# A change to a kernel

A Trainium2 kernel in Tile for eight cores. Each change is traced through the code before it is run; then its result is given, and at the end why.

## The inputs

From the reference program:

~~~python
kernel_name = 'mk_hybrid_d1_jaxref_r4_710573'
~~~

The reference program's inputs, by name, type and shape, before any split over the cores:

~~~text
L0_attn_a_x: bfloat16 [16, 512, 256]
L0_attn_a_in_proj_w: bfloat16 [256, 1024]
L0_attn_a_in_proj_b: bfloat16 [1024]
L0_attn_a_conv_w: bfloat16 [512, 1, 4]
L0_attn_a_conv_b: bfloat16 [512]
L0_attn_a_x_proj_w: bfloat16 [512, 544]
L0_attn_a_x_proj_b: bfloat16 [544]
L0_attn_a_dt_proj_w: bfloat16 [16, 512]
L0_attn_a_dt_proj_b: bfloat16 [512]
L0_attn_a_D: bfloat16 [512]
L0_attn_a_out_proj_w: bfloat16 [512, 256]
L0_attn_a_out_proj_b: bfloat16 [256]
L0_attn_b_w_q: bfloat16 [256, 256]
L0_attn_b_w_k: bfloat16 [256, 256]
L0_attn_b_w_v: bfloat16 [256, 256]
L0_ffn_Wr: bfloat16 [256, 8]
L0_ffn_W1: bfloat16 [8, 256, 1024]
L0_ffn_b1: bfloat16 [8, 1024]
L0_ffn_W2: bfloat16 [8, 1024, 256]
L0_ffn_b2: bfloat16 [8, 256]
~~~

## The kernel

This version passes the check below. Lines that stand in the diff are not repeated here, as marked.

~~~python
import concourse.bass as bass
from concourse import mybir
BF = mybir.dt.bfloat16
F32 = mybir.dt.float32
ALU = mybir.AluOpType
AF = mybir.ActivationFunctionType
AX = mybir.AxisListType
DM, DI, NS, T, NB = 256, 512, 16, 512, 2
E, H, CAP = 8, 1024, 80
EPS = 1e-5
BIG = 30000.0
def input_shard_spec():
    return {"L0_attn_a_x": (("core_a", "core_b", "hbm"), None, None)}
class K:
    turn = 0
    tags, sfx = ["mA", "mB"], "A"
    def __init__(self, tc, ins, out):
        self.tc, self.nc, self.ins, self.out = tc, tc.nc, {k: v[:] for k, v in ins.items()}, out[:]
    def mm(self, out, lhsT, rhs, start=True, stop=True):
        self.nc.tensor.matmul(out, lhsT, rhs, start=start, stop=stop, skip_group_check=True)
    def act(self, out, in_, func, **kw):
        self.nc.scalar.activation(out, in_, func, **kw)
    def ptag(self):
        self.turn += 1
        return self.tags[self.turn % len(self.tags)]
    def ps(self):
        return self.psum.tile([128, 512], F32, name="mm", tag=self.ptag())
    def psb(self):
# ... lines 29 to 39 stand in the diff
        A = "L0_attn_a_"
        ld = nc.sync.dma_start
        self.x_in = []
        for b in range(NB):
            self.x_in.append(self.big.tile([128, 2, 2, DM], BF, name=f"xin{b}"))
        def load_x(b, eng):
            src = ins[A + "x"][b].rearrange("(h p r) c -> p r h c", h=2, p=128, r=2)
# ... lines 47 to 60 stand in the diff
        nc.scalar.dma_start(out=rows[12:16, :], in_=ins[A + "x_proj_b"][32:544].rearrange("(r p) -> r p", p=128))
        nc.scalar.dma_start(out=rows[16:20, :], in_=ins[A + "dt_proj_b"].rearrange("(r p) -> r p", p=128))
        nc.scalar.dma_start(out=rows[20:24, :], in_=ins[A + "D"].rearrange("(r p) -> r p", p=128))
        nc.scalar.dma_start(out=rows[24:25, :], in_=ins[A + "x_proj_b"][0:128].rearrange("(r p) -> r p", p=128))
        load_x(1, nc.sync)
        self.w_xp = c.tile([128, 4, 544], BF, name="w_xp")
        ld(out=self.w_xp[:], in_=ins[A + "x_proj_w"].rearrange("(k p) n -> p k n", p=128))
        self.w_dt = c.tile([128, DI], BF, name="w_dt")
        nc.gpsimd.memset(self.w_dt[:], 0.0)
        ld(out=self.w_dt[0:16, :], in_=ins[A + "dt_proj_w"])
        self.bbp = c.tile([128, NS], BF, name="bbp")
        nc.gpsimd.memset(self.bbp[:], 0.0)
        ld(out=self.bbp[0:1, :], in_=ins[A + "x_proj_b"][16:32].rearrange("(o n) -> o n", o=1))
        self.nhalf = c.tile([128, 4], F32, name="nhalf")
        nc.gpsimd.memset(self.nhalf[:], -0.5)
        self.row0 = self.masked("row0", ALU.not_equal, 0, 0.0, 1.0, [[0, 128]])
        p = self.psb()
# ... lines 78 to 86 stand in the diff
                nc.gpsimd.tensor_scalar(self.cdiag[:, d, k, :], self.ident[:], cwf[:, d, k : k + 1], 0.0, ALU.mult, ALU.add)
    def setup2(self):
        nc, ins = self.nc, self.ins
        c = self.const
        A = "L0_attn_a_"
        ld = nc.sync.dma_start
        for d in range(4):
            nc.gpsimd.tensor_scalar(self.ddiag[:, d, :], self.ident[:], self.vec[:, 20 + d : 21 + d], 0.0, ALU.mult, ALU.add)
        self.w_out = c.tile([128, 4, DM], BF, name="w_out")
        ld(out=self.w_out[:], in_=ins[A + "out_proj_w"].rearrange("(k p) n -> p k n", p=128))
        self.opb = c.tile([128, DM], BF, name="opb")
        nc.gpsimd.memset(self.opb[:], 0.0)
# ... lines 99 to 111 stand in the diff
        self.w1 = self.big.tile([128, E, 2, H], BF, name="w1")
        for e in range(E):
            ld(out=self.w1[:, e], in_=ins["L0_ffn_W1"][e].rearrange("(k p) n -> p k n", p=128))
        self.lt = self.masked("lt", ALU.is_ge, 0, 0.0, 1.0, [[-1, 128]])
        self.le = self.masked("le", ALU.is_gt, 0, 0.0, 1.0, [[-1, 128]])
        self.ones = c.tile([128, 128], BF, name="ones")
# ... lines 118 to 128 stand in the diff
                for ck in range(2):
                    nc.tensor.transpose(p[:, dk * 256 + ck * 128 : dk * 256 + ck * 128 + 128], src[:, ck, dk * 128 : dk * 128 + 128], self.ident[:])
            nc.vector.tensor_copy(dst[:], p[:, 0:512].rearrange("p (a b) -> p a b", a=2))
        self.wqk = c.tile([128, 2, DM], BF, name="wqk")
        p = self.ps()
        for ck in range(2):
            for dk in range(2):
                self.mm(p[:, ck * 256 : ck * 256 + 256], wqT[:, dk, ck * 128 : ck * 128 + 128], wkT[:, dk, :], start=(ck == 0 and dk == 0), stop=(dk == 1))
        nc.vector.tensor_copy(self.wqk[:], p[:].rearrange("p (a b) -> p a b", a=2))
    def load_w2(self):
        self.w2 = []
        for e in range(E):
# ... lines 141 to 146 stand in the diff
        mv = pool.tile([128, 4, 2], F32, name="mv", tag="mv" + self.sfx)
        for j in range(4):
# ... lines 149 to 161 stand in the diff
                nc.tensor.transpose(p[:, cc * 512 + j * 128 : cc * 512 + j * 128 + 128], xn[:, j, cc * 128 : cc * 128 + 128], self.ident[:])
        xnT = pool.tile([128, 2, T], BF, name="xnT", tag="xnT" + self.sfx, bufs=1)
        nc.vector.tensor_copy(xnT[:], p[:].rearrange("p (a b) -> p a b", a=2))
        return xn, xnT
    def buf(self, b, name, shape, off):
        if b == 0:
            return self.w2p.tile(shape, BF, name=name + "0", offset=off)
        tag = "xcs1" if off == 16384 else name + "1"
        return self.mp.tile(shape, BF, name=name + "1", tag=tag)
    def mamba_a(self, b):
        nc = self.nc
        m = self.mp
        S = self.st[b]
        x = self.x_in[b][:].rearrange("p r h c -> p (r h) c")
        xn, xnT = self.ln(x, self.sp)
# ... lines 177 to 187 stand in the diff
            taps = [[(1, 0), (0, 1), (1, 1), (0, 2)], [(0, 1), (1, 1), (0, 2), (1, 2)]]
            for r in range(2):
# ... lines 190 to 200 stand in the diff
        S = self.st[b]
        xcs = S["xcs"]
        xcf = xcs[:].rearrange("p d r k -> p d (r k)")
        p = self.ps()
        for k in range(4):
            self.mm(p[:], self.w_xp[:, k, 0:128], xcf[:, k, :], start=k == 0, stop=k == 3)
        ds = m.tile([128, T], BF, name="ds", tag="ds")
        nc.vector.tensor_scalar(ds[:], p[:], self.vec[:, 24:25], None, ALU.add)
        p = self.ps()
        for j in range(4):
            for k in range(4):
                self.mm(p[:, j * 16 : j * 16 + 16], xcf[:, k, j * 128 : j * 128 + 128], self.w_xp[:, k, 16:32], start=(j == 0 and k == 0), stop=False)
            self.mm(p[:, j * 16 : j * 16 + 16], self.row0[:], self.bbp[:], start=False)
        Bt = m.tile([128, 4, NS], BF, name="Bt", tag="Bt")
        nc.vector.tensor_copy(Bt[:], p[:, 0:64].rearrange("p (a b) -> p a b", a=4))
        Bs = m.tile([128, 2], F32, name="Bs", tag="Bs")
        nc.vector.tensor_reduce(Bs[:], Bt[:, 0:2, :], AX.X, ALU.add)
        dB = self.buf(b, "dB", [128, 4, NS, 128], 0)
        for j in range(4):
            nc.gpsimd.affine_select(out=dB[:, j], in_=Bt[:, j, :].unsqueeze(2).to_broadcast([128, NS, 128]), pattern=[[0, NS], [-1, 128]], compare_op=ALU.is_equal, fill=0.0, base=0, channel_multiplier=1)
# ... lines 221 to 238 stand in the diff
        vT = m.tile([128, 2, 2, DI], BF, name="vT", tag="vT", bufs=2)
        dT = m.tile([128, 2, DI], BF, name="dT", tag="dT", bufs=2)
        for r in range(3):
            p = self.psb()
            for h in range(2):
                for d in range(4):
                    src = v[:, d, r, h * 128 : h * 128 + 128] if r < 2 else dl[:, d, 1, h * 128 : h * 128 + 128]
                    nc.tensor.transpose(p[:, h * 512 + d * 128 : h * 512 + d * 128 + 128], src, self.ident[:])
            dst = vT[:, r] if r < 2 else dT[:]
            nc.vector.tensor_copy(dst, p[:].rearrange("p (a b) -> p a b", a=2))
        S.update(dB=dB, dS=dS, u=u, dl=dl, vT=vT, dT=dT)
    def mamba_c(self, b):
        nc = self.nc
        m = self.mp
        S = self.st[b]
        x, sz, dB, dS, u, dl, vT, dT = (S[k] for k in ("x", "sz", "dB", "dS", "u", "dl", "vT", "dT"))
        yg = self.buf(b, "yg", [128, 4, T], 16384)
        for dp in range(2):
            ys = []
            lam = m.tile([128, 2, 256], F32, name="lam", tag="lam")
            nc.vector.tensor_tensor(lam[:], dl[:, dp * 2 : dp * 2 + 2, 0, 0:256], dl[:, dp * 2 : dp * 2 + 2, 1, 0:256], ALU.add)
            nc.vector.memset(lam[:, :, 0:1], BIG)
            a1 = m.tile([128, 2, 256], BF, name="a1", tag="a1")
            self.act(a1[:], lam[:], AF.Exp, scale=-1.0)
            for dd in range(2):
                d = dp * 2 + dd
                y = self.psum.tile([128, 2, 256], F32, name="y", tag="y")
                self.mm(y[:].rearrange("p a b -> p (a b)"), self.ddiag[:, d, :], u[:, d, :], start=True, stop=False)
                for h in range(2):
# ... lines 268 to 277 stand in the diff
                nc.gpsimd.tensor_tensor(W[:], ee[:], vbc, ALU.mult)
                for i in range(2):
                    n = np_ * 2 + i
                    if i == 0:
                        self.act(ap[:, :, 0, :], lam[:], AF.Exp, scale=-float(n + 1))
                        nc.gpsimd.tensor_tensor(ap[:, :, 1, :], ap[:, :, 0, :], a1[:], ALU.mult)
                    self.act(ae[:, :, i, :], dl[:, dp * 2 : dp * 2 + 2, 0, 1:257], AF.Exp, scale=-float(n + 1))
                for dd in range(2):
                    d = dp * 2 + dd
                    c = self.psum.tile([128, 2, 256], F32, name="c", tag="c")
                    for h in range(2):
                        self.mm(c[:, :, h * 128 : h * 128 + 128], vT[:, 1, h, d * 128 : d * 128 + 128], dB[:, 2 + h, np_ * 2 : np_ * 2 + 2, :], start=h == 0, stop=False)
# ... lines 290 to 309 stand in the diff
                for d in range(4):
# ... lines 311 to 336 stand in the diff
        p = self.ps()
        first = True
        for r in range(2):
            for h in range(2):
                j = r * 2 + h
                terms = []
                for r2 in range(2):
                    if h == 1:
                        terms.append((self.ones, r2 * 2))
                    terms.append((self.le if r2 < r else self.lt, r2 * 2 + h))
                for i, (msk, j2) in enumerate(terms):
# ... lines 348 to 420 stand in the diff
                j = jp * 2 + jj
# ... lines 422 to 427 stand in the diff
                j = r * 2 + h
                nh = h + 1
                p = self.ps()
                pv = p[:].rearrange("p (r h k) -> p r h k", r=2, h=2)
                for cc in range(2):
# ... lines 433 to 456 stand in the diff
        with self.tc.collective(replica_groups=[list(range(8))], shared_outs=[every[:]], sems=1) as cc:
            (recv,) = cc.sems
            inc = cc.remote_dma_broadcast_einops(every[:], fin[:].rearrange("p a b -> p (a b)"), remote_sem=recv, repeat="R p f -> S p R f")
            cc.wait_inc(recv, inc, acquire=[every[:]])
        dst = self.out.rearrange("(R b) (h p r) c -> b r h p R c", b=NB, h=2, p=128, r=2)
        src = every[:].rearrange("p R (r h c) -> r h p R c", r=2, h=2)
# ... lines 463 to 508 stand in the diff
~~~

## The check

Each version is built for the chip and then run in the instruction-level simulator with its race detector on. The run must end, and the outputs must be finite and agree with the reference within bounds. A version can fail by a data race, a semaphore race, a deadlock, NaN or inf, wrong values, a read of memory that it has not written, or a refusal by the build. The simulator fills memory that was never written with NaN and refuses most reads of bytes that still belong to an earlier tile. Tile gives a tile its slot at its first write; tiles of one tag take their slots in the order in which the code first writes them, while other ready work may be reordered; a deadlock over slots is found when the kernel is built.

## Change 1, to the kernel above

~~~diff
--- before.py
+++ after.py
@@ -29,11 +29,16 @@
         return self.psum.tile([128, 1024], BF, name="mmb", tag=self.ptag())
     def masked(self, name, cmp, base, fill_in, fill, pat, shape=None, cm=1, dt=BF, src=None):
         nc = self.nc
-        t = self.const.tile(shape or [128, 128], dt, name=name)
+        t = src
         if src is None:
+            t = self.last = self.const.tile(shape or [128, 128], dt, name=name)
             nc.gpsimd.memset(t[:], fill_in)
         nc.gpsimd.affine_select(out=t[:], in_=t[:], pattern=pat, compare_op=cmp, fill=fill, base=base, channel_multiplier=cm)
         return t
+    def ft(self, name, shape, off, dt=BF):
+        return self.fp.tile(shape, dt, name=name, offset=off)
+    def st_(self, name, shape, dt=F32):
+        return self.sp.tile(shape, dt, name=name, tag=name + self.sfx, bufs=1)
     def setup(self):
         nc, ins = self.nc, self.ins
         c = self.const
@@ -47,14 +52,14 @@
             for r in range(2):
                 eng.dma_start(out=self.x_in[b][:, r, :, :], in_=src[:, r, :, :])
         load_x(0, nc.sync)
-        rows = self.tmp.tile([128, 128], BF, name="rows")
+        rows = self.ft("rows", [128, 128], 12288)
         nc.gpsimd.memset(rows[:], 0.0)
         self.ident = self.masked("ident", ALU.not_equal, 0, 0.0, 1.0, [[-1, 128]])
-        cw = self.tmp.tile([128, 4, 4], BF, name="cw")
+        cw = self.ft("cw", [128, 4, 4], 12544)
         nc.scalar.dma_start(out=rows[0:8, :], in_=ins[A + "in_proj_b"].rearrange("(r p) -> r p", p=128))
         nc.scalar.dma_start(out=cw[:], in_=ins[A + "conv_w"].rearrange("(d p) o k -> p d (o k)", p=128))
         nc.scalar.dma_start(out=rows[8:12, :], in_=ins[A + "conv_b"].rearrange("(r p) -> r p", p=128))
-        self.w_in = self.tmp.tile([128, 2, 2 * DI], BF, name="w_in")
+        self.w_in = self.ft("w_in", [128, 2, 2 * DI], 0)
         win = ins[A + "in_proj_w"].rearrange("(k p) n -> p k n", p=128)
         ld(out=self.w_in[:, :, 0:512], in_=win[:, :, 0:512])
         ld(out=self.w_in[:, :, 512:1024], in_=win[:, :, 512:1024])
@@ -78,9 +83,9 @@
         nc.tensor.transpose(p[:, 0:128], rows[:], self.ident[:])
         self.vec = c.tile([128, 32], F32, name="vec")
         nc.vector.tensor_copy(self.vec[:], p[:, 0:32])
-        cwf = self.tmp.tile([128, 4, 4], F32, name="cwf")
+        cwf = self.ft("cwf", [128, 4, 4], 12576, F32)
         nc.vector.tensor_copy(cwf[:], cw[:])
-        self.cdiag = self.tmp.tile([128, 4, 4, 128], BF, name="cdiag")
+        self.cdiag = self.ft("cdiag", [128, 4, 4, 128], 4096)
         self.ddiag = c.tile([128, 4, 128], BF, name="ddiag")
         for d in range(4):
             for k in range(4):
@@ -99,13 +104,22 @@
         ld(out=self.opb[0:1, :], in_=ins[A + "out_proj_b"].rearrange("(o n) -> o n", o=1))
         self.w_r = c.tile([128, 2, E], BF, name="w_r")
         ld(out=self.w_r[:], in_=ins["L0_ffn_Wr"].rearrange("(k p) n -> p k n", p=128))
-        self.b1p = c.tile([128, E, 128], BF, name="b1p")
-        nc.gpsimd.memset(self.b1p[:], 0.0)
-        ld(out=self.b1p[0:8, :, :], in_=ins["L0_ffn_b1"].rearrange("e (k p) -> k e p", p=128))
-        self.b2p = c.tile([128, DM], BF, name="b2p")
-        nc.gpsimd.memset(self.b2p[:], 0.0)
-        ld(out=self.b2p[0:8, :], in_=ins["L0_ffn_b2"])
-        self.w_q, self.w_k = [self.tmp.tile([128, 2, DM], BF, name=f"w_{n}") for n in "qk"]
+        rows = self.ft("rowsB", [128, 128], 12800)
+        nc.gpsimd.memset(rows[:], 0.0)
+        ld(out=rows[0:64, :], in_=ins["L0_ffn_b1"].rearrange("e (k p) -> (e k) p", p=128))
+        for cc in range(2):
+            ld(out=rows[64 + 8 * cc : 72 + 8 * cc, :], in_=ins["L0_ffn_b2"][:, cc * 128 : cc * 128 + 128])
+        p = self.psb()
+        nc.tensor.transpose(p[:, 0:128], rows[:], self.ident[:])
+        self.b1 = c.tile([128, E, 8], F32, name="b1")
+        nc.vector.tensor_copy(self.b1[:], p[:, 0:64].rearrange("p (a b) -> p a b", a=E))
+        self.b1h = c.tile([128, E, 8], BF, name="b1h")
+        nc.vector.tensor_copy(self.b1h[:], p[:, 0:64].rearrange("p (a b) -> p a b", a=E))
+        self.nb1 = c.tile([128, E, 8], F32, name="nb1")
+        nc.vector.tensor_scalar(self.nb1[:], self.b1[:], -1.0, None, ALU.mult)
+        self.b2 = c.tile([128, 2, E], F32, name="b2")
+        nc.vector.tensor_copy(self.b2[:], p[:, 64:80].rearrange("p (a b) -> p a b", a=2))
+        self.w_q, self.w_k = [self.ft(f"w_{n}", [128, 2, DM], 8192 + 1024 * i) for i, n in enumerate("qk")]
         self.w_v = c.tile([128, 2, DM], BF, name="w_v")
         for n, t in zip("qkv", (self.w_q, self.w_k, self.w_v)):
             ld(out=t[:], in_=ins[f"L0_attn_b_w_{n}"].rearrange("(k p) n -> p k n", p=128))
@@ -118,11 +132,12 @@
         nc.gpsimd.memset(self.ones[:], 1.0)
         self.negl = self.masked("negl", ALU.is_ge, 0, 0.0, -1e9, [[-1, 128]])
         self.negs = self.masked("negs", ALU.is_gt, 0, 0.0, -1e9, [[-1, 128]])
-        self.ind = self.masked("ind", ALU.not_equal, 0, 0.0, 1.0, [[-1, 8], [0, CAP]], shape=[128, 8, CAP])
+        self.masked("emask", ALU.is_ge, 0, 1.0, 0.0, [[128, 5], [-CAP, E]], shape=[128, 5, E])
+        self.emask = self.masked("emask", ALU.is_ge, CAP - 1, 1.0, 0.0, [[-128, 5], [CAP, E]], shape=[128, 5, E], cm=-1, src=self.last)
         self.iota1 = c.tile([128, CAP], BF, name="iota1")
         nc.gpsimd.iota(self.iota1[:], pattern=[[1, CAP]], base=1, channel_multiplier=0, allow_small_or_imprecise_dtypes=True)
-        wqT = self.tmp.tile([128, 2, DM], BF, name="wqT")
-        wkT = self.tmp.tile([128, 2, DM], BF, name="wkT")
+        wqT = self.ft("wqT", [128, 2, DM], 10240)
+        wkT = self.ft("wkT", [128, 2, DM], 11264)
         for src, dst in ((self.w_q, wqT), (self.w_k, wkT)):
             p = self.psb()
             for dk in range(2):
@@ -141,6 +156,12 @@
             t = self.w2p.tile([128, 8, DM], BF, name=f"w2_{e}", offset=e * 4096)
             self.nc.sync.dma_start(out=t[:], in_=self.ins["L0_ffn_W2"][e].rearrange("(k p) n -> p k n", p=128))
             self.w2.append(t)
+        p = self.ps()
+        for e in range(E):
+            for cc in range(2):
+                for hc in range(4, 8):
+                    self.mm(p[:, cc * 8 + e : cc * 8 + e + 1], self.w2[e][:, hc, cc * 128 : cc * 128 + 128], self.b1h[:, e, hc : hc + 1], start=(e == 0 and cc == 0 and hc == 4), stop=hc == 7)
+        self.nc.vector.tensor_tensor(self.b2[:], self.b2[:], p[:, 0:16].rearrange("p (a b) -> p a b", a=2), ALU.add)
     def ln(self, x, pool):
         nc = self.nc
         st = pool.tile([128, 4, 6], F32, name="st", tag="st" + self.sfx)
@@ -149,13 +170,12 @@
             nc.vector.bn_stats(st[:, j, :], x[:, j, :])
             nc.vector.bn_aggr(mv[:, j, :], st[:, j, :])
         rs = pool.tile([128, 4], F32, name="rs", tag="rs" + self.sfx)
-        nc.vector.tensor_scalar(rs[:], mv[:, :, 1], EPS, None, ALU.add)
-        nc.gpsimd.tensor_tensor(rs[:], rs[:], self.nhalf[:], ALU.pow)
+        nc.gpsimd.tensor_scalar(rs[:], mv[:, :, 1], EPS, -0.5, ALU.add, ALU.pow)
         xn = pool.tile([128, 4, DM], BF, name="xn", tag="xn" + self.sfx, bufs=1)
         nm = pool.tile([128, 4], F32, name="nm", tag="nm" + self.sfx)
         nc.vector.scalar_tensor_tensor(nm[:], mv[:, :, 0], -1.0, rs[:], ALU.mult, ALU.mult)
         for j in range(4):
-            nc.gpsimd.tensor_scalar(xn[:, j, :], x[:, j, :], rs[:, j : j + 1], nm[:, j : j + 1], ALU.mult, ALU.add)
+            nc.vector.tensor_scalar(xn[:, j, :], x[:, j, :], rs[:, j : j + 1], nm[:, j : j + 1], ALU.mult, ALU.add)
         p = self.psb()
         for cc in range(2):
             for j in range(4):
@@ -177,11 +197,12 @@
         xcs = self.buf(b, "xcs", [128, 4, 2, 256], 16384)
         sz = self.buf(b, "sz", [128, 4, T], 20480)
         S.update(x=x, xcs=xcs, sz=sz)
+        yield
         for d in range(4):
             p = self.ps()
             for cc in range(2):
                 self.mm(p[:], self.w_in[:, cc, d * 128 : d * 128 + 128], xnT[:, cc, :], start=cc == 0, stop=cc == 1)
-            xp = self.rp.tile([128, 2, 258], BF, name="xp", tag="xp")
+            xp = self.mp.tile([128, 2, 258], BF, name="xp", tag="xp")
             nc.gpsimd.memset(xp[:, :, 0:2], 0.0)
             nc.vector.tensor_scalar(xp[:, :, 2:258], p[:].rearrange("p (a b) -> p a b", a=2), self.vec[:, d : d + 1], None, ALU.add)
             q = self.ps()
@@ -190,11 +211,13 @@
                 for k, (sr, off) in enumerate(taps[r]):
                     self.mm(q[:, r * 256 : r * 256 + 256], self.cdiag[:, d, k, :], xp[:, sr, off : off + 256], start=(r == 0 and k == 0), stop=k == 3)
             self.act(xcs[:, d, :, :], q[:].rearrange("p (a b) -> p a b", a=2), AF.Silu, bias=self.vec[:, 8 + d : 9 + d])
+            yield
         for d in range(4):
             p = self.ps()
             for cc in range(2):
                 self.mm(p[:], self.w_in[:, cc, 512 + d * 128 : 512 + d * 128 + 128], xnT[:, cc, :], start=cc == 0, stop=cc == 1)
             self.act(sz[:, d, :], p[:], AF.Silu, bias=self.vec[:, 4 + d : 5 + d])
+            yield
     def mamba_b(self, b):
         nc = self.nc
         m = self.mp
@@ -221,18 +244,21 @@
         dS = m.tile([128, 2, 128], BF, name="dS", tag="dS", bufs=2)
         for h in range(2):
             nc.vector.tensor_scalar(dS[:, h, :], self.ident[:], Bs[:, h : h + 1], None, ALU.mult)
+        yield
         u = self.buf(b, "u", [128, 4, T], 24576)
         for d in range(4):
             p = self.ps()
             for k in range(4):
                 self.mm(p[:], self.w_xp[:, k, 32 + d * 128 : 32 + d * 128 + 128], xcf[:, k, :], start=k == 0, stop=k == 3)
             self.act(u[:, d, :], p[:], AF.Identity, bias=self.vec[:, 12 + d : 13 + d])
+        yield
         dl = self.buf(b, "dl", [128, 4, 2, 258], 28672)
         nc.gpsimd.memset(dl[:, :, :, 256:258], 0.0)
         for d in range(4):
             p = self.ps()
             self.mm(p[:], self.w_dt[:, d * 128 : d * 128 + 128], ds[:])
             self.act(dl[:, d, :, 0:256], p[:].rearrange("p (a b) -> p a b", a=2), AF.Softplus, bias=self.vec[:, 16 + d : 17 + d])
+        yield
         v = self.buf(b, "v", [128, 4, 2, 256], 16384)
         for d in range(4):
             nc.vector.tensor_tensor(v[:, d], dl[:, d, :, 0:256], u[:, d, :].rearrange("p (a b) -> p a b", a=2), ALU.mult)
@@ -268,10 +294,10 @@
                     self.mm(y[:, 0, h * 128 : h * 128 + 128], vT[:, 0, h, d * 128 : d * 128 + 128], dS[:, h, :], start=False, stop=False)
                 ys.append(y)
             for np_ in range(NS // 2):
-                ap = self.rp.tile([128, 2, 2, 256], BF, name="ap", tag="ap", bufs=3)
-                ae = self.rp.tile([128, 2, 2, 256], BF, name="ae", tag="ae", bufs=3)
-                W = self.rp.tile([128, 2, 2, 256], BF, name="W", tag="W", bufs=3)
-                ee = self.rp.tile([128, 2, 2, 256], BF, name="ee", tag="ee")
+                ap = self.mp.tile([128, 2, 2, 256], BF, name="ap", tag="ap", bufs=3)
+                ae = self.mp.tile([128, 2, 2, 256], BF, name="ae", tag="ae", bufs=3)
+                W = self.mp.tile([128, 2, 2, 256], BF, name="W", tag="W", bufs=3)
+                ee = self.mp.tile([128, 2, 2, 256], BF, name="ee", tag="ee")
                 for i in range(2):
                     self.act(ee[:, i], dT[:, :, dp * 256 : dp * 256 + 256], AF.Exp, scale=-float(np_ * 2 + i + 1))
                 vbc = vT[:, 0, :, dp * 256 : dp * 256 + 256].unsqueeze(1).to_broadcast([128, 2, 2, 256])
@@ -290,20 +316,22 @@
                     for i in range(2):
                         for h in range(2):
                             self.mm(c[:, i, h * 128 : h * 128 + 128], W[:, i, h, dd * 128 : dd * 128 + 128], dB[:, h, np_ * 2 + i, :], start=False, stop=(i == 1 and h == 1))
-                    hh = self.rp.tile([128, 2, 256], BF, name="hh", tag="hh", bufs=3)
+                    hh = self.mp.tile([128, 2, 256], BF, name="hh", tag="hh", bufs=3)
                     nc.vector.tensor_tensor_scan(hh[:].rearrange("p a b -> p (a b)"), ap[:, dd].rearrange("p a b -> p (a b)"), c[:].rearrange("p a b -> p (a b)"), 0.0, ALU.mult, ALU.add)
-                    g = self.rp.tile([128, 2, 256], BF, name="g", tag="g", bufs=3)
+                    g = self.mp.tile([128, 2, 256], BF, name="g", tag="g", bufs=3)
                     nc.vector.tensor_tensor(g[:], ae[:, dd], hh[:], ALU.mult)
                     last = np_ == NS // 2 - 1
                     for i in range(2):
                         self.mm(ys[dd][:, 1, :], self.ident[:], hh[:, i, :], start=False, stop=False)
                         self.mm(ys[dd][:, 0, 1:256], self.ident[:], g[:, i, 0:255], start=False, stop=last and i == 1)
+                yield
             for dd in range(2):
                 d = dp * 2 + dd
                 nc.vector.tensor_tensor(yg[:, d, :], ys[dd][:].rearrange("p a b -> p (a b)"), sz[:, d, :], ALU.mult)
         xr = self.big.tile([128, 4, DM], F32, name=f"xr{b}")
+        S["xr"] = xr
         for jp in range(2):
-            p = self.ps()
+            p = self.psum.tile([128, 512], F32, name="o", tag="c")
             for jj in range(2):
                 j = jp * 2 + jj
                 o = p[:, jj * 256 : jj * 256 + 256]
@@ -311,26 +339,26 @@
                     self.mm(o, yg[:, d, j * 128 : j * 128 + 128], self.w_out[:, d, :], start=(jj == 0 and d == 0), stop=False)
                 self.mm(o, self.row0[:], self.opb[:], start=False)
             nc.vector.tensor_tensor(xr[:, jp * 2 : jp * 2 + 2, :], x[:, jp * 2 : jp * 2 + 2, :], p[:].rearrange("p (a b) -> p a b", a=2), ALU.add)
-        return xr
+        yield
     def moe(self, xr, out=None):
         nc = self.nc
-        s, f = self.sp, self.fp
-        xn, xnT = self.ln(xr, s)
+        xn, xnT = self.ln(xr, self.sp)
+        yield
         p = self.ps()
         for j in range(4):
             for cc in range(2):
                 self.mm(p[:, j * 8 : j * 8 + 8], xnT[:, cc, j * 128 : j * 128 + 128], self.w_r[:, cc, :], start=(j == 0 and cc == 0), stop=cc == 1)
-        lg = s.tile([128, 4, E], F32, name="lg", tag="lg")
+        lg = self.st_("lg", [128, 4, E], F32)
         nc.vector.tensor_copy(lg[:], p[:, 0:32].rearrange("p (a b) -> p a b", a=4))
-        m8 = s.tile([128, 4, 8], F32, name="m8", tag="m8")
+        m8 = self.st_("m8", [128, 4, 8], F32)
         for j in range(4):
             nc.vector.max(m8[:, j, :], lg[:, j, :])
-        sel = s.tile([128, 4, E], BF, name="sel", tag="sel")
+        sel = self.st_("sel", [128, 4, E], BF)
         nc.vector.tensor_tensor(sel[:], lg[:], m8[:, :, 1:2].to_broadcast([128, 4, E]), ALU.is_ge)
-        ex = s.tile([128, 4, E], F32, name="ex", tag="ex")
+        ex = self.st_("ex", [128, 4, E], F32)
         nc.vector.tensor_tensor(ex[:], lg[:], m8[:, :, 0:1].to_broadcast([128, 4, E]), ALU.subtract)
         self.act(ex[:], ex[:], AF.Exp)
-        sm = s.tile([128, 4], F32, name="sm", tag="sm")
+        sm = self.st_("sm", [128, 4], F32)
         nc.vector.tensor_reduce(sm[:], ex[:], AX.X, ALU.add)
         nc.vector.reciprocal(sm[:], sm[:])
         nc.vector.tensor_tensor(ex[:], ex[:], sm[:].unsqueeze(2).to_broadcast([128, 4, E]), ALU.mult)
@@ -348,73 +376,93 @@
                     self.mm(p[:, j * 8 : j * 8 + 8], msk[:], sel[:, j2, :], start=first, stop=i == len(terms) - 1)
                     first = False
         pos = p[:, 0:32].rearrange("p (a b) -> p a b", a=4)
-        kp = s.tile([128, 4, E], F32, name="kp", tag="kp")
+        kp = self.st_("kp", [128, 4, E], F32)
         nc.vector.scalar_tensor_tensor(kp[:], pos, float(CAP), sel[:], ALU.is_lt, ALU.mult)
-        q1 = s.tile([128, 4, E], BF, name="q1", tag="q1")
+        q1 = self.st_("q1", [128, 4, E], BF)
         nc.vector.scalar_tensor_tensor(q1[:], pos, 1.0, kp[:], ALU.add, ALU.mult)
-        pk = s.tile([128, 4, E], BF, name="pk", tag="pk")
+        pk = self.st_("pk", [128, 4, E], BF)
         nc.vector.tensor_tensor(pk[:], ex[:], kp[:], ALU.mult)
-        S = f.tile([128, 4, E, CAP], BF, name="S", tag="S")
+        S = self.ft("S", [128, 4, E, CAP], 2560)
         nc.vector.tensor_tensor(S[:].rearrange("p a b c -> p (a b) c"), self.iota1[:].unsqueeze(1).to_broadcast([128, 32, CAP]), q1[:].rearrange("p a b -> p (a b)").unsqueeze(2).to_broadcast([128, 32, CAP]), ALU.is_equal)
-        bT = f.tile([128, 2, E, CAP], BF, name="bT", tag="bT")
+        yield
+        bT = self.ft("bT", [128, 2, E, CAP], 0)
         for cc in range(2):
             for eh in range(2):
                 p = self.ps()
                 for j in range(4):
                     self.mm(p[:, 0:320], xn[:, j, cc * 128 : cc * 128 + 128], S[:, j, eh * 4 : eh * 4 + 4, :], start=j == 0, stop=j == 3)
                 self.act(bT[:, cc, eh * 4 : eh * 4 + 4, :], p[:, 0:320].rearrange("p (a b) -> p a b", a=4), AF.Copy)
-        p = self.ps()
-        for e in range(E):
+        yield
+        Sf = S[:].rearrange("p j e c -> p j (e c)")
+        p = self.ps()
+        for k in range(5):
             for j in range(4):
-                self.mm(p[0:CAP, e : e + 1], S[:, j, e, :], pk[:, j, e : e + 1], start=(e == 0 and j == 0), stop=j == 3)
-        gt = s.tile([128, E], F32, name="gt", tag="gt")
-        nc.vector.tensor_copy(gt[0:CAP, :], p[0:CAP, 0:E])
-        ST = f.tile([128, E, T], BF, name="ST", tag="ST")
-        for e2 in range(4):
+                self.mm(p[:, k * 8 : k * 8 + 8], Sf[:, j, k * 128 : k * 128 + 128], pk[:, j, :], start=(k == 0 and j == 0), stop=j == 3)
+        gm = self.st_("gm", [128, 5, E])
+        nc.vector.tensor_tensor(gm[:], p[:, 0:40].rearrange("p (a b) -> p a b", a=5), self.emask[:], ALU.mult)
+        gt = self.st_("gt", [128, 5])
+        nc.vector.tensor_reduce(gt[:], gm[:], AX.X, ALU.add)
+        ST = self.ft("ST", [128, 5, T], 7680)
+        for k0 in (0, 2, 4):
+            nk = min(2, 5 - k0)
             p = self.psb()
-            for ee in range(2):
+            for k in range(nk):
                 for j in range(4):
-                    nc.tensor.transpose(p[0:CAP, ee * 512 + j * 128 : ee * 512 + j * 128 + 128], S[:, j, e2 * 2 + ee, :], self.ident[:])
-            nc.vector.tensor_copy(ST[0:CAP, e2 * 2 : e2 * 2 + 2, :], p[0:CAP, :].rearrange("p (a b) -> p a b", a=2))
-        ys = f.tile([128, E, DM], BF, name="ys", tag="S")
-        for e in range(E):
-            hs = self.rp.tile([128, 8, CAP], BF, name="hs", tag="hs")
-            for hf in range(2):
-                p = self.ps()
-                self.mm(p[:, 0:320], self.b1p[:, e, :], self.ind[:, hf * 4 : hf * 4 + 4, :], start=True, stop=False)
-                for hq in range(4):
-                    hc = hf * 4 + hq
-                    for cc in range(2):
-                        self.mm(p[:, hq * 80 : hq * 80 + 80], self.w1[:, e, cc, hc * 128 : hc * 128 + 128], bT[:, cc, e, :], start=False, stop=cc == 1)
-                src = p[:, 0:320].rearrange("p (a b) -> p a b", a=4)
-                if hf == 0:
-                    self.act(hs[:, 0:4, :], src, AF.Relu)
-                else:
-                    nc.vector.tensor_scalar(hs[:, 4:8, :], src, 0.0, None, ALU.max)
-            p = self.ps()
-            self.mm(p[0:CAP, 0:DM], self.ind[:, e, :], self.b2p[:], start=True, stop=False)
-            for hc in range(8):
-                self.mm(p[0:CAP, 0:DM], hs[:, hc, :], self.w2[e][:, hc, :], start=False, stop=hc == 7)
-            self.act(ys[0:CAP, e, :], p[0:CAP, 0:DM], AF.Copy, scale=gt[0:CAP, e : e + 1])
+                    nc.tensor.transpose(p[:, k * 512 + j * 128 : k * 512 + j * 128 + 128], Sf[:, j, (k0 + k) * 128 : (k0 + k) * 128 + 128], self.ident[:])
+            nc.vector.tensor_copy(ST[:, k0 : k0 + nk, :], p[:, 0 : nk * 512].rearrange("p (a b) -> p a b", a=nk))
+        yield
+        ys = self.ft("ys", [128, 5, DM], 2560)
+        yT = self.ft("yT", [128, 2, E, CAP], 5120)
+        yTf = yT[:].rearrange("p a e c -> p a (e c)")
+        for es, ks in (((0, 1, 2), (0,)), ((3, 4, 5), (1, 2)), ((6, 7), (3, 4))):
+            py = self.ps()
+            pyv = py[:, 0 : len(es) * 160].rearrange("p (e a c) -> p e a c", a=2, c=CAP)
+            for ei, e in enumerate(es):
+                hs = self.ft("hs", [128, 8, CAP], 19968 + 1280 * (e % 2))
+                for hf in range(2):
+                    p = self.ps()
+                    for hq in range(4):
+                        hc = hf * 4 + hq
+                        for cc in range(2):
+                            self.mm(p[:, hq * 80 : hq * 80 + 80], self.w1[:, e, cc, hc * 128 : hc * 128 + 128], bT[:, cc, e, :], start=(hq == 0 and cc == 0), stop=cc == 1)
+                    if hf == 0:
+                        for hq in range(4):
+                            self.act(hs[:, hq, :], p[:, hq * 80 : hq * 80 + 80], AF.Relu, bias=self.b1[:, e, hq : hq + 1])
+                    else:
+                        nc.vector.tensor_tensor(hs[:, 4:8, :], p[:, 0:320].rearrange("p (a b) -> p a b", a=4), self.nb1[:, e, 4:8].unsqueeze(2).to_broadcast([128, 4, CAP]), ALU.max)
+                for cc in range(2):
+                    for hc in range(8):
+                        self.mm(pyv[:, ei, cc, :], self.w2[e][:, hc, cc * 128 : cc * 128 + 128], hs[:, hc, :], start=(ei == 0 and cc == 0 and hc == 0), stop=hc == 7)
+                yield
+            ne = len(es)
+            nc.vector.tensor_tensor(yT[:, :, es[0] : es[0] + ne, :].rearrange("p a e c -> p e a c"), pyv, self.b2[:, :, es[0] : es[0] + ne].rearrange("p a e -> p e a").unsqueeze(3).to_broadcast([128, ne, 2, CAP]), ALU.add)
+            p = self.psb()
+            for i, k in enumerate(ks):
+                for cc in range(2):
+                    nc.tensor.transpose(p[:, i * 256 + cc * 128 : i * 256 + cc * 128 + 128], yTf[:, cc, k * 128 : k * 128 + 128], self.ident[:])
+            for i, k in enumerate(ks):
+                self.act(ys[:, k, :], p[:, i * 256 : i * 256 + 256], AF.Copy, scale=gt[:, k : k + 1])
+            yield
         for jp in range(2):
             p = self.ps()
             for jj in range(2):
                 j = jp * 2 + jj
-                for e in range(E):
-                    self.mm(p[:, jj * 256 : jj * 256 + 256], ST[0:CAP, e, j * 128 : j * 128 + 128], ys[0:CAP, e, :], start=(jj == 0 and e == 0), stop=e == 7)
+                for k in range(5):
+                    self.mm(p[:, jj * 256 : jj * 256 + 256], ST[:, k, j * 128 : j * 128 + 128], ys[:, k, :], start=(jj == 0 and k == 0), stop=k == 4)
             dst = xr if out is None else out
             nc.vector.tensor_tensor(dst[:, jp * 2 : jp * 2 + 2, :], xr[:, jp * 2 : jp * 2 + 2, :], p[:].rearrange("p (a b) -> p a b", a=2), ALU.add)
+        yield
     def attn(self, xr):
         nc = self.nc
-        s, f = self.sp, self.fp
-        xn, xnT = self.ln(xr, s)
-        qT = f.tile([128, 2, T], BF, name="qT", tag="bT")
+        xn, xnT = self.ln(xr, self.sp)
+        yield
+        qT = self.ft("qT", [128, 2, T], 0)
         for ck in range(2):
             p = self.ps()
             for cc in range(2):
                 self.mm(p[:], self.wqk[:, cc, ck * 128 : ck * 128 + 128], xnT[:, cc, :], start=cc == 0, stop=cc == 1)
             self.act(qT[:, ck, :], p[:], AF.Copy)
-        vv = f.tile([128, 4, DM], BF, name="vv", tag="S")
+        vv = self.ft("vv", [128, 4, DM], 2560)
         for jp in range(2):
             p = self.ps()
             for jj in range(2):
@@ -422,6 +470,7 @@
                 for cc in range(2):
                     self.mm(p[:, jj * 256 : jj * 256 + 256], xnT[:, cc, j * 128 : j * 128 + 128], self.w_v[:, cc, :], start=(jj == 0 and cc == 0), stop=cc == 1)
             nc.vector.tensor_copy(vv[:, jp * 2 : jp * 2 + 2, :], p[:].rearrange("p (a b) -> p a b", a=2))
+        yield
         kv = xnT[:].rearrange("p a (r h k) -> p a r h k", r=2, h=2)
         for r in range(2):
             for h in range(2):
@@ -433,24 +482,25 @@
                     self.mm(pv[:, :, 0:nh, :], qT[:, cc, j * 128 : j * 128 + 128], kv[:, cc, :, 0:nh, :], start=cc == 0, stop=False)
                 for r2 in range(2):
                     self.mm(pv[:, r2, h, :], self.ident[:], (self.negl if r2 <= r else self.negs)[:], start=False, stop=r2 == 1)
-                mx = s.tile([128, 1], F32, name="mx", tag="mx")
+                mx = self.sp.tile([128, 1], F32, name="mx", tag="mx" + self.sfx)
                 nc.vector.tensor_reduce(mx[:], pv[:, :, 0:nh, :], AX.XYZ, ALU.max)
                 nc.vector.tensor_scalar(mx[:], mx[:], -1.0 / 16.0, None, ALU.mult)
-                pe = f.tile([128, 2, 2, 128], BF, name="pe", tag="pe", bufs=2)
-                sm = s.tile([128, 1], F32, name="asm", tag="asm")
+                pe = self.ft("pe", [128, 2, 2, 128], 15872 + 1024 * (j % 2))
+                sm = self.sp.tile([128, 1], F32, name="asm", tag="asm" + self.sfx)
                 self.act(pe[:, :, 0:nh, :], pv[:, :, 0:nh, :], AF.Exp, scale=1.0 / 16.0, bias=mx[:], accum_out=sm[:])
                 nc.vector.reciprocal(sm[:], sm[:])
                 pt = self.psb()
                 blocks = [(r2, h2) for r2 in range(2) for h2 in range(nh)]
                 for i, (r2, h2) in enumerate(blocks):
                     nc.tensor.transpose(pt[:, i * 128 : i * 128 + 128], pe[:, r2, h2, :], self.ident[:])
-                pT = f.tile([128, 4, 128], BF, name="pT", tag="pT", bufs=2)
+                pT = self.ft("pT", [128, 4, 128], 17920 + 1024 * (j % 2))
                 n = len(blocks)
                 nc.vector.tensor_copy(pT[:, 0:n, :], pt[:, 0 : n * 128].rearrange("p (a b) -> p a b", a=n))
                 o = self.ps()
                 for i, (r2, h2) in enumerate(blocks):
                     self.mm(o[:, 0:DM], pT[:, i, :], vv[:, r2 * 2 + h2, :], start=i == 0, stop=i == n - 1)
                 nc.vector.scalar_tensor_tensor(xr[:, j, :], o[:, 0:DM], sm[:], xr[:, j, :], ALU.mult, ALU.add)
+                yield
     def gather(self, b, fin):
         nc = self.nc
         every = self.gp.tile([128, 8, 4 * DM], BF, name=f"every{b}", tag="every")
@@ -463,46 +513,65 @@
         for r in range(2):
             for h in range(2):
                 (nc.sync if r else nc.scalar).dma_start(out=dst[b, r, h], in_=src[r, h])
+    def rest(self, b):
+        xr = self.st[b]["xr"]
+        yield from self.moe(xr)
+        yield from self.attn(xr)
+        fin = self.sp.tile([128, 4, DM], BF, name=f"fin{b}", bufs=1)
+        yield from self.moe(xr, out=fin)
+        self.st[b]["fin"] = fin
+    def step(self, strm, n=1):
+        gen, self.tags, self.sfx, pool = strm
+        if pool is not None:
+            self.fp = pool
+        for _ in range(n):
+            try:
+                next(gen)
+            except StopIteration:
+                return False
+        return True
+    def drain(self, strm):
+        while self.step(strm):
+            pass
     def run(self):
         tc = self.tc
         self.st = [{}, {}]
-        ALLT = ["mA", "mB", "c", "y"]
+        ALLT, LO, HI = ["mA", "mB", "c", "y"], ["mA", "mB"], ["c", "y"]
         with (
             tc.sbuf_pool(name="const", bufs=1) as self.const,
             tc.sbuf_pool(name="big", bufs=1) as self.big,
             tc.sbuf_pool(name="sp", bufs=2) as self.sp,
-            tc.sbuf_pool(name="rp", bufs=2) as self.rp,
             tc.sbuf_pool(name="w2p", bufs=1) as self.w2p,
+            tc.sbuf_pool(name="fp", bufs=1) as fp,
             tc.psum_pool(name="psum", bufs=2) as self.psum,
         ):
+            self.fp = fp
             with tc.sbuf_pool(name="mp", bufs=1) as self.mp:
-                with tc.sbuf_pool(name="tmp", bufs=1) as self.tmp:
-                    self.tags, self.sfx = ALLT, "A"
-                    self.setup()
-                    self.mamba_a(0)
-                    self.mamba_a(1)
-                    self.mamba_b(0)
-                    self.tags = ["mA"]
-                    self.setup2()
-                with tc.sbuf_pool(name="fp", bufs=1, reuse_waits="tile") as self.fp:
-                    xr = [self.mamba_c(0)]
-                    self.load_w2()
-                    self.mamba_b(1)
-                    fin = []
-                    self.tags, self.sfx = ["mB"], "B"
-                    self.moe(xr[0])
-                    self.attn(xr[0])
-                    fin.append(self.sp.tile([128, 4, DM], BF, name="fin", tag="fin", bufs=1))
-                    self.moe(xr[0], out=fin[0])
-                    self.tags, self.sfx = ["mA"], "A"
-                    xr.append(self.mamba_c(1))
-            with tc.sbuf_pool(name="fp2", bufs=1, reuse_waits="tile") as self.fp, tc.sbuf_pool(name="gp", bufs=1, reuse_waits="tile") as self.gp:
-                    self.gather(0, fin[0])
-                    self.tags, self.sfx = ALLT, "B"
-                    self.moe(xr[1])
-                    self.attn(xr[1])
-                    fin.append(self.sp.tile([128, 4, DM], BF, name="fin", tag="fin", bufs=1))
-                    self.moe(xr[1], out=fin[1])
-                    self.gather(1, fin[1])
+                self.tags, self.sfx = ALLT, "A"
+                self.setup()
+                self.drain((self.mamba_a(0), ALLT, "A", fp))
+                self.drain((self.mamba_b(0), ALLT, "A", fp))
+                self.drain((self.mamba_a(1), LO, "B", fp))
+                c0 = (self.mamba_c(0), HI, "A", fp)
+                self.step(c0, 4)
+                self.tags = LO
+                self.setup2()
+                b1 = (self.mamba_b(1), LO, "B", fp)
+                while self.step(c0, 2):
+                    self.step(b1)
+                self.drain(b1)
+                self.tags = LO
+                self.load_w2()
+                c1 = (self.mamba_c(1), HI, "A", fp)
+                r0 = (self.rest(0), LO, "B", fp)
+                while self.step(c1):
+                    self.step(r0)
+            with tc.sbuf_pool(name="fp2", bufs=1, reuse_waits="tile") as fp2, tc.sbuf_pool(name="gp", bufs=2, reuse_waits="tile") as self.gp:
+                r1 = (self.rest(1), HI, "A", fp2)
+                while self.step(r0):
+                    self.step(r1)
+                self.gather(0, self.st[0]["fin"])
+                self.drain((r1[0], ALLT, "A", fp2))
+                self.gather(1, self.st[1]["fin"])
 def kernel(tc, ins, outs):
     K(tc, ins, outs[0]).run()
~~~

### Trace

**Step 1. The diff, hunk by hunk.**
- `masked` takes `src` as the target tile and records `self.last`. New helpers are `ft` (fixed offset in `self.fp`) and `st_` (tag plus suffix, bufs=1).
- Setup: `rows`, `cw`, `w_in`, `cwf`, `cdiag` move from `tmp` to offsets in `fp`.
- `setup2`: `b1p`/`b2p` become transposed `b1`, `b1h`, `nb1`, `b2`. `w_q`, `w_k`, `wqT`, `wkT` move to `fp`. `ind` becomes `emask`.
- `load_w2`: 64 matmuls fold W2·b1 into `b2`.
- `ln`: `rs` by one gpsimd add/pow, `xn` on the vector engine.
- `mamba_a/b/c`, `moe`, `attn`: yields are added, and `rp` tiles go to `mp`, but `hs` to `fp`. The output projection uses PSUM tag "c".
- `moe`: packs 640 slots as 5×128 and accumulates three experts in `py`.
- `run`: streams interleave, and `mamba_c(0)` starts before `setup2`.

**Step 2. `masked` and `emask`.** Does the second call hit the first call's tile? `self.last` is set when `src is None`, and no `masked` call comes between the two. The first pass keeps p+128k−80e ≥ 0, the second keeps 79+80e−128k−p ≥ 0, so slot 128k+p belongs to expert e exactly. At k=4, p=127 the slot is 639, and e=7 gives 639 ≤ 639, kept. Correct.

**Step 3. Offsets in `fp`.** Setup: `w_in` 0–4096, `cdiag` 4096–8192, `w_q` to 9216, `w_k` to 10240, `wqT` to 11264, `wkT` to 12288, `rows` to 12544, `cw` to 12576, `cwf` to 12640, `rowsB` 12800–13056. These are disjoint. MoE: `bT` 0–2560, `S` to 7680, `ST` to 12800, `hs` 19968–22528. `ys` 2560–5120 and `yT` 5120–7680 lie on `S`, whose last readers are the `ST` transposes, written earlier in the code. Attention: `pe` 15872–17920 and `pT` 17920–19968 alternate by `j % 2`. No live pair overlaps.

**Step 4. Space, since it is near the limit.**
- const: 13984 bytes, padded to 32.
- big: 4096 + 32768 + 8192 = 45056.
- sp: 768 + 8192 + 4096 + 1856 + 256 = 15168.
- w2p: 28672 + 4128 = 32800.
- fp: 22528.
- mp: 32800 for batch 1's buffers, 2208 for `ds`/`Bt`/`Bs`/`dS`, 12288 for `vT`/`dT`, 3072 for `lam`/`a1`, 1056 for `xp`, 20480 for `ap`/`ae`/`W`/`ee`, 6144 for `hh`/`g`: 78048.

The sum is 207584. The Trainium skill's SBUF page leaves about 208 KiB, 212992 bytes, after the descriptor scratch. It fits. After `mp` closes, `fp2` 22528 plus `gp` 32768 is smaller than `mp`.

**Step 5. Bias algebra.** `rows[0:64]` holds (e k), so its transpose gives `b1[p, e, k]` with hidden index 128k+p, as `w2` is laid out. For hc 4–7, max(x, −b) = relu(x+b) − b. The missing b is restored by `load_w2`, which sums W2·b1h over hc 4–7 into columns cc·8+e. `b2[:, cc, e]` comes from transposed columns 64+8cc+e. The algebra agrees.

**Step 6. PSUM.** In `load_w2` only the first matmul has `start`. The other column groups find clear bits and overwrite, which the Trainium skill's PSUM page gives as a valid idiom for disjoint columns. `gm` and `py` follow the same form, with `start` once per bank. `py` occupies one of two slots of its tag from its first write after the first expert's two `p` tiles, and the `p` tiles use the remaining slot. At most two of one tag are live. `mamba_c` holds both "y" slots while LO streams use mA and mB only. No stall is seen here.

**Step 7. `ln`.** `nc.gpsimd.tensor_scalar(rs[:], mv[:, :, 1], EPS, -0.5, ALU.add, ALU.pow)` reads and writes SBUF, so the ban on PSUM for that engine is not touched. `xn` takes `rs` and `nm` as fp32 [128,1] scalars, both of one dtype. Legal.

**Step 8. Streams.** `mamba_c` has 8+8+1 = 17 yields. `self.step(c0, 4)` takes four. The loop of twos goes 6, 8, …, 16, then reaches 17 and StopIteration, so c0 ends before `load_w2` overwrites `w2p`. `mamba_b(1)` has three yields and finishes at its fourth step; the later ones return False. `st[1]["xr"]` is set before `rest(1)` first runs.

**Step 9. What does the early start of `c0` read?** Order in `run`: `setup()`, mamba_a(0), mamba_b(0), mamba_a(1), then `self.step(c0, 4)`, then `self.setup2()`. Each name read in the first four steps needs a writer before that point. `dl`, `u`, `vT`, `dT`, `dB`, `dS` come from mamba_b(0), and `ident` from setup. `w_out`, `opb`, `row0` are needed only after yield 16, by when setup2 has run.

One name is left: `self.mm(y[:]..., self.ddiag[:, d, :], u[:, d, :], start=True, stop=False)`. It runs in the first `next`, dp=0, d=0 and 1, before any yield. `self.ddiag = c.tile([128, 4, 128], BF, name="ddiag")` in `setup` only makes the tile. The loop after it in `setup` fills `self.cdiag[:, d, k, :]`, not `ddiag`.

**Step 10. Is `ddiag` written elsewhere earlier?** Its only printed write is the first loop of `setup2`: `nc.gpsimd.tensor_scalar(self.ddiag[:, d, :], self.ident[:], self.vec[:, 20 + d : 21 + d], ...)`. It lies between the hunks ending at `for k in range(4):` and starting at `self.opb[0:1, :]`, so the diff neither moves nor removes it. The old order ran `setup2()` before `mamba_c(0)`; the new one runs it after four steps.

Dependencies follow code order, so the late write becomes a write after a read and cannot feed the earlier matmul. d=0 and d=1 read 256-byte rows per partition that nothing has written, in a tile that has no slot yet because a slot comes at the first write. d=2 and d=3 belong to dp=1, after step 8 of c0, and are sound.

**Step 11. Weighing.** The read of `ddiag` is certain on every schedule and is the earliest fault in the code. It should show as a read of unwritten memory, either refused at the tile or found as NaN filler in the stationary operand. NaN in `y` would be a consequence of the same read, and a refusal by the builder over the slotless tile is a lesser possibility. The remaining places closed. The forecast is a failure by a read of memory never written.

Verdict before the run: it reads memory that it has not written, or goes out of bounds (chance of passing: 3 in 100).

### Result

The version was refused by the build.

~~~text
AssertionError: tensor_scalar on nc.gpsimd: op0=add and op1=pow must each be one of bypass, add, subtract, mult, max, min, is_equal, is_gt, is_ge, is_le, is_lt, the Pool engine's TENSOR_SCALAR op set (neuron-cc: NCC_IXCG966 "Instruction engine check failed (Pool)"; a bit-vector op pair is a Vector-engine-only form there, NCC_IBIR766). not_equal and the bit-vector ops run on nc.vector.tensor_scalar; divide, pow, mod and abs_max on neither engine's tensor_scalar
~~~

## Trying a fix

The message refuses a Pool `tensor_scalar` with op0=add and op1=pow. The only printed match is the changed line in `ln`, whose operators are `ALU.add, ALU.pow`. Step 7 checked memory and dtypes, not the operator set. The first `ln` call traced stops the build. Vector's `tensor_scalar` refuses pow too, so a repair can use add on Vector and pow through the earlier Pool `tensor_tensor` with `nhalf`, still set in `setup`. Other printed Pool `tensor_scalar` calls use mult and add. The refusal hid steps 9 and 10: `self.step(c0, 4)` reads `ddiag` before `setup2` writes it. Writing it in `setup`, beside `cdiag`, supplies the operand and keeps the early start; moving `setup2` forward would lose the interleaving.

~~~diff
--- before.py
+++ after.py
@@ -91,4 +91,6 @@
             for k in range(4):
                 nc.gpsimd.tensor_scalar(self.cdiag[:, d, k, :], self.ident[:], cwf[:, d, k : k + 1], 0.0, ALU.mult, ALU.add)
+        for d in range(4):
+            nc.gpsimd.tensor_scalar(self.ddiag[:, d, :], self.ident[:], self.vec[:, 20 + d : 21 + d], 0.0, ALU.mult, ALU.add)
     def setup2(self):
         nc, ins = self.nc, self.ins
@@ -96,6 +98,4 @@
         A = "L0_attn_a_"
         ld = nc.sync.dma_start
-        for d in range(4):
-            nc.gpsimd.tensor_scalar(self.ddiag[:, d, :], self.ident[:], self.vec[:, 20 + d : 21 + d], 0.0, ALU.mult, ALU.add)
         self.w_out = c.tile([128, 4, DM], BF, name="w_out")
         ld(out=self.w_out[:], in_=ins[A + "out_proj_w"].rearrange("(k p) n -> p k n", p=128))
@@ -171,5 +171,6 @@
             nc.vector.bn_aggr(mv[:, j, :], st[:, j, :])
         rs = pool.tile([128, 4], F32, name="rs", tag="rs" + self.sfx)
-        nc.gpsimd.tensor_scalar(rs[:], mv[:, :, 1], EPS, -0.5, ALU.add, ALU.pow)
+        nc.vector.tensor_scalar(rs[:], mv[:, :, 1], EPS, None, ALU.add)
+        nc.gpsimd.tensor_tensor(rs[:], rs[:], self.nhalf[:], ALU.pow)
         xn = pool.tile([128, 4, DM], BF, name="xn", tag="xn" + self.sfx, bufs=1)
         nm = pool.tile([128, 4], F32, name="nm", tag="nm" + self.sfx)
~~~

The restored pair passed in the earlier kernel, and `nhalf` is written before any `ln` call. `ident` and `vec` are ready where `ddiag` is now filled, before the first read in `mamba_c(0)`. No tile is added, so the space total of 207584 bytes stands. What remains is a fault hidden by the build refusal, in the overlapping `fp` offsets, the interleaved PSUM slots or left-out lines. None is evident in the printed code, so a pass is the likelier outcome. Chance of passing: 77 in 100.

The patched version passed the check.

The run confirms that restoring the add and `pow` pair clears the refusal, and that the check passes with `ddiag` filled in `setup`; the patched version was not run on a chip. The patch cures the refusal and gives up only the fused `rs` instruction. The `ddiag` hunk was not tested alone, so its need rests on the code. The paragraph before the patch says "moving `setup2` forward would lose the interleaving", which is too strong: calling it just before `self.step(c0, 4)` would lose only the early start, since the later loops stay.

## Why change 1 failed

The rule comes from the message: each op of a Pool `tensor_scalar` must be on a short list, whatever memory its operands lie in. Before the change, the power ran as a Pool `tensor_tensor` with `nhalf`, a form that the passing kernel had shown to build.

The rule for `ddiag`, which no run reached, is that an operand of a plain matmul must be written earlier in code order than its first read. Before the change, `setup2()` stood ahead of `mamba_c(0)`.

On a chip. The build refuses this version, so no program exists and nothing reaches a chip.

The trace in hindsight. Step 7 went wrong. It quoted the very line and closed it with "the ban on PSUM for that engine is not touched" and "Legal", testing the memory and the dtypes but not the ops. The removed pair was a hint: the kernel before the change kept a `nhalf` tile solely to do `pow` as a `tensor_tensor`. The exact rule stands in the message.

Steps 9 and 10 found a second fault by sound order. It lay behind the refusal, so no run shows its outcome. The patched version does not have it, since it fills `ddiag` in `setup`.

Step 11's "earliest" was false: `mamba_a(0)` calls `ln`, and so reaches the refused line, before `mamba_c(0)` reads `ddiag`. Its "The remaining places closed" fell with Step 7, and the verdict named the wrong kind of failure.

To carry over. When a change moves an op to another engine or instruction form, or fuses two instructions into one, check each op against the set that the engine's instruction form accepts, apart from operand memory and dtype; a helper tile in the replaced code that exists only to feed another form is a reason to doubt the fusion.
